# A change to a kernel

A Trainium2 kernel in raw Bass. Each change is traced through the code before it is run; then its result is given, and at the end why.

## The inputs

From the reference program:

~~~python
kernel_name = 'mk_pixart_resid_d1_seqx_r4_2f8f26'
~~~

The reference program's inputs, by name, type and shape:

~~~text
x: float32 [2, 1024, 256]
ctx_1024: float32 [2, 154, 256]
condB_tau: float32 [2]
fside_BxS2_0: float32 [2, 154]
L0_xcond_Wq: float32 [256, 256]
L0_xcond_bq: float32 [256]
L0_xcond_Wk: float32 [256, 256]
L0_xcond_bk: float32 [256]
L0_xcond_Wv: float32 [256, 256]
L0_xcond_bv: float32 [256]
L0_xcond_Wo: float32 [256, 256]
L0_xcond_bo: float32 [256]
L0_ffn_router_w: float32 [256, 8]
L0_ffn_router_b: float32 [8]
L0_ffn_w1: float32 [8, 256, 2048]
L0_ffn_b1: float32 [8, 2048]
L0_ffn_w2: float32 [8, 1024, 256]
L0_ffn_b2: float32 [8, 256]
~~~

## The kernel

This version passes the check below. Parts that the changes do not touch are left out, as marked.

~~~python
from contextlib import ExitStack
import numpy as np
import concourse.bass as bass
from concourse import mybir
ALU = mybir.AluOpType
ACT = mybir.ActivationFunctionType
AX_X = mybir.AxisListType.X
F32 = mybir.dt.float32
BF16 = mybir.dt.bfloat16
I32 = mybir.dt.int32
U32 = mybir.dt.uint32
P = 128
BATCH, SEQ, DIM = 2, 1024, 256
HEADS, HDIM = 16, 16
CTX = 154
CTX_PAD = 160
HEAD_ROWS = 128
REST = CTX - HEAD_ROWS
EXPERTS, HIDDEN = 8, 1024
EPS = 1e-5
SCALE = HDIM ** -0.5
TOKENS = BATCH * SEQ
TILES = TOKENS // P
CHUNK = 512
CHUNKS = TOKENS // CHUNK
CHUNKS_LAST = CHUNKS - 1
TPC = CHUNK // P
KD = DIM // P
GROUPS = HEADS // 4
SLOT_TILES = TOKENS // P + EXPERTS - 1
QUARTERS = 4
HQ = HIDDEN // QUARTERS
KH = HQ // P
HIDDEN_BLOCKS = 2 * KH
BANK = 512
Q_PARTS = (0, 0, 0, 1, 1, 2)
K_PARTS = (0, 1, 2, 0, 1, 0)
SPLIT = len(Q_PARTS) * HDIM
STACK = SPLIT + 3
STACK_T = STACK + 3
HEADS_PER_BANK = BANK // CTX
HALF_BANKS = -(-(HEADS // KD) // HEADS_PER_BANK)
SCORE_BANKS = KD * HALF_BANKS
UNITS_PER_GROUP = 5
UNITS = GROUPS * UNITS_PER_GROUP
EXPERT_W = KD * 2 * HQ + KH * DIM
EARLY_EXPERTS = 2
MAX_AT = ((-1, 20), (0, 1))
UNIT_AT = 3
OUT_PERIOD = 4
TURN_O, NORMALISE, TURN_ON, COPY_ON, PROJECT, RESIDUAL, NORM2, TURN_X2, COPY_X2, ROUTE, LOGITS = 2, 3, 4, 5, 5, 6, 8, 10, 11, 12, 13
STATS1_AT = {2: (-1, 1), 3: (0, 2)}
NORM1_AT = {2: (-1, 5), 3: (0, 6)}
Q_AT = {1: (-1, 2), 2: (-1, 11), 3: (0, 9)}
TURN_X, PROJECT_0, PROJECT_1, LESS_HIGH_0, LESS_HIGH_1, LESS_MID_0, LESS_MID_1 = 0, 2, 4, 5, 6, 8, 9
HALF = HEADS // KD
PAIRS = len(Q_PARTS)
PROBS = 6
WARM_UPS = 20
BUSY_BEFORE_O, BUSY_BEFORE_FIRST, BUSY_BEFORE_RANK = 5, 8, 4
BUSY_BEFORE_REST, BUSY_BEFORE_ROOMS, BUSY_BEFORE_FFN = 6, 3, 18
GATHERS = 4
RING = 3
ROUND_AT = 1.5 * 2.0 ** 30
MAX_TILES = TOKENS // P
ARGMAX_AT = {0: (CHUNKS_LAST, 2), 1: (CHUNKS_LAST, 6)}
RANK_AT = {0: (CHUNKS_LAST, 3), 1: (CHUNKS_LAST, 7)}
PLACE_AT = {0: (CHUNKS_LAST, 4), 1: (CHUNKS_LAST, 8)}
def constants():
    p = np.arange(P)
    parts = {
        "ident": np.eye(P),
        "rest_rows": ((p[:, None] // 32 == np.arange(4)[None, :]) & (p[:, None] % 32 < REST)) * 1.0,
        "upper": (p[:, None] < p[None, :]) * 1.0,
        "minus_lane": np.tile(-p, (P, 1)),
        "first_expert": np.tile(EXPERTS - np.arange(EXPERTS), (P, 1)),
        "room_rounded": np.tile(ROUND_AT + P * p, (P, 1)),
        "token_number": P * np.arange(TILES)[None, :] + p[:, None] + 1,
        "slot_start": np.tile(P * np.arange(SLOT_TILES), (P, 1)),
        "room_start": np.tile(TOKENS * np.arange(EXPERTS), (P, 1)),
        "of_expert": (p[:, None] // MAX_TILES == np.arange(EXPERTS)[None, :]) * 1.0,
        "within_room": P * (p % MAX_TILES)[:, None],
        "one8": np.ones((P, EXPERTS)),
        "spare_row": 1 + TOKENS + np.stack([np.tile(p[:, None], (1, SLOT_TILES)),
                                            P * np.arange(SLOT_TILES)[None, :] + p[:, None]], axis=1).reshape(P, -1),
        "carry": np.tile((np.arange(EXPERTS * TILES) % TILES > 0) * 1.0, (P, 1)),
    }
    at, spans = 0, {}
    for name, a in parts.items():
        spans[name] = (at, at + a.shape[1])
        at += a.shape[1]
    return np.concatenate([np.asarray(a, np.float32) for a in parts.values()], axis=1), spans
CONSTANTS, SPANS = constants()
FIRST_CONSTANTS = SPANS["rest_rows"][1]
def build(nc, x, ctx_t, tau, delta, wq, bq, wk, bk, wv, bv, wo, bo, rw, rb, weights, b1, b2, const, ones, minus_ones, out,
          q_parts, k_parts, d_parts, rows):
    ctx = ExitStack()
    early = ExitStack()
    with ctx:
        def sb(name, shape, dt=F32, stack=ctx):
            return stack.enter_context(nc.sbuf_tensor(name, shape, dt))
        def bank(name):
            return ctx.enter_context(nc.psum_tensor(name, [P, BANK], F32))
        def sem(name):
            return ctx.enter_context(nc.semaphore(name))
        consts = sb("consts", [P, CONSTANTS.shape[1]])
        slot_row = sb("slot_row", [P, 2, SLOT_TILES], U32)
        tile_expert = sb("tile_expert", [1, SLOT_TILES], I32)
        def const_of(name):
            return consts[:, SPANS[name][0]:SPANS[name][1]]
        ident = const_of("ident")
        warm = sb("warm", [P, CHUNK], BF16)
        ident_b = sb("ident_b", [P, P], BF16)[:, :]
        b1_sb = sb("b1_sb", [P, QUARTERS * EXPERTS, HIDDEN_BLOCKS])
        sb("first_experts", [P, EARLY_EXPERTS * EXPERT_W], stack=early)
        q_stack = sb("q_stack", [P, 3, HEADS, CHUNK], BF16, early)
        xn = sb("xn", [P, 2, TPC, DIM], stack=early)
        xn_t = sb("xn_t", [P, KD, CHUNK], stack=early)
        q_split = sb("q_split", [P, 2, KD, 3, CHUNK], BF16, early)
        k_stack = sb("k_stack", [P, BATCH, HEADS, CTX_PAD], BF16, early)
        wq_by_digit = sb("wq_by_digit", [P, KD, DIM], stack=early)
        minus_ident_b = sb("minus_ident_b", [P, P], BF16, early)
        row_max = sb("row_max", [P, 2, KD, TPC, HALF], stack=early)
        max_rest = sb("max_rest", [P, KD, TPC, HALF], stack=early)
        max_split = sb("max_split", [P, KD, TPC, 3, HALF], BF16, early)
        max_t = sb("max_t", [P, KD, CHUNK], BF16, early)
        v_main = sb("v_main", [P, BATCH, HEADS, 32], stack=early)
        v_rest = sb("v_rest", [P, BATCH, GROUPS, 4, 32], stack=early)
        x_sb = sb("x_sb", [P, TILES, DIM], stack=early)
        row_buf = sb("row_buf", [P, TPC, 2 * DIM], stack=early)
        bo_sb = sb("bo_sb", [P, DIM], stack=early)
        wo_sb = sb("wo_sb", [P, KD, DIM], stack=early)
        rw_sb = sb("rw_sb", [P, KD, EXPERTS], stack=early)
        rb_sb = sb("rb_sb", [P, EXPERTS], stack=early)
        bq_sb = sb("bq_sb", [P, KD], stack=early)
        bk_sb = sb("bk_sb", [P, KD], stack=early)
        bv_sb = sb("bv_sb", [P, DIM], stack=early)
        tau_sb = sb("tau_sb", [P, BATCH], stack=early)
        stats1 = sb("stats1", [P, TILES, 6], stack=early)
        mv1 = sb("mv1", [P, TILES, 2], stack=early)
        var1 = sb("var1", [P, TILES], stack=early)
        rstd1 = sb("rstd1", [P, TILES], stack=early)
        stats2 = sb("stats2", [P, TILES, 6], stack=early)
        mv2 = sb("mv2", [P, TILES, 2], stack=early)
        var2 = sb("var2", [P, TILES], stack=early)
        rstd2 = sb("rstd2", [P, TILES], stack=early)
        sigmoid_of = sb("sigmoid_of", [P, 1], stack=early)
        minus_half = sb("minus_half", [P, TPC], stack=early)
        logits = sb("logits", [P, TILES, EXPERTS], stack=early)
        upper_b = sb("upper_b", [P, P], BF16, early)
        ones_b = sb("ones_b", [P, P], BF16, early)
        setup = early.enter_context(ExitStack())
        q_rest = sb("q_rest", [P, KD, CHUNK], stack=setup)
        wq_sb = sb("wq_sb", [P, KD, DIM], stack=setup)
        wk_sb = sb("wk_sb", [P, KD, DIM], stack=setup)
        wk_by_digit = sb("wk_by_digit", [P, KD, DIM], stack=setup)
        wv_sb = sb("wv_sb", [P, KD, DIM], stack=setup)
        v_tmp = sb("v_tmp", [P, BATCH, 2, DIM], stack=setup)
        ctx_sb = sb("ctx_sb", [P, KD, BATCH, CTX_PAD], stack=setup)
        k_full = sb("k_full", [P, BATCH, KD, CTX_PAD], stack=setup)
        k_rest = sb("k_rest", [P, BATCH, KD, CTX_PAD], stack=setup)
        k_split = sb("k_split", [P, BATCH, KD, 3, CTX_PAD], BF16, setup)
        delta_sb = sb("delta_sb", [BATCH, CTX], stack=setup)
        delta_rest = sb("delta_rest", [BATCH, CTX], stack=setup)
        delta_split = sb("delta_split", [BATCH, 3, CTX], BF16, setup)
        setup.close()
        probs = sb("probs", [P, PROBS, CHUNK], stack=early)
        attn_t = sb("attn_t", [P, 2, GROUPS, CHUNK], stack=early)
        inverse = sb("inverse", [P, TPC, HEADS], stack=early)
        attn = sb("attn", [P, TPC, DIM], stack=early)
        attn_nt = sb("attn_nt", [P, TPC, KD, P], stack=early)
        x2n_t = sb("x2n_t", [P, TPC, KD, P], stack=early)
        best = sb("best", [P, TILES], stack=early)
        key = sb("key", [P, TPC, EXPERTS], stack=early)
        onehot_b = sb("onehot_b", [P, TILES, EXPERTS], BF16, early)
        before = sb("before", [P, CHUNKS, EXPERTS], BF16, early)
        chunk_count = sb("chunk_count", [P, EXPERTS], stack=early)
        place = sb("place", [P, TPC, EXPERTS], stack=early)
        slot = sb("slot", [P, TILES], stack=early)
        room = sb("room", [P, TILES], stack=early)
        slot_lane = sb("slot_lane", [P, TILES], stack=early)
        room_hot = sb("room_hot", [P, TILES, P], stack=early)
        token_at = sb("token_at", [P, TILES, P], stack=early)
        first_tokens = sb("first_tokens", [P, P], stack=early)
        room_tokens = sb("room_tokens", [P, P], stack=early)
        rounded = sb("rounded", [P, EXPERTS], stack=early)
        last_slot = sb("last_slot", [P, EXPERTS], stack=early)
        span_of = sb("span_of", [P, 2, EXPERTS], stack=early)
        room_span = sb("room_span", [P, 2], stack=early)
        room_slot = sb("room_slot", [P, 1], stack=early)
# ... lines 191 to 206 left out
        banks = [bank(f"bank{n}") for n in range(8)]
        score_ps, st_ps, o_ps, work_ps = banks[0:2], banks[2:4], banks[4:6], banks[6:8]
        h_ps, y_ps, xin_ps = banks[0:3], banks[3:6], banks[6:8]
        s_ident = sem("s_ident")
# ... lines 211 to 247 left out
        xt_ready = sem("xt_ready")
        xt_copied = sem("xt_copied")
# ... lines 250 to 310 left out
        def stack_slot(c):
            return (c + 2) % 3
        def route_due(c, i, table):
            return [chunk for chunk, at in table.items() if (c, i) == at]
        def out_ps(t):
            n = t % TPC if t >= TILES - TPC else 0
            return (work_ps, score_ps, st_ps, o_ps)[n]
        def slot_used(sem_of, engine, n, j):
            if j < RING:
                back = j + SLOT_TILES - max(i for i in range(SLOT_TILES) if i % RING == j)
            else:
                back = RING
            if not isinstance(n, int) or n >= back:
                engine.wait_ge(sem_of, n - back + 1)
        STEPS = SCORE_BANKS * TPC
        SCHEDULE = [(c, i) for c in range(-1, CHUNKS) for i in range(STEPS)] + [(CHUNKS, 0), (CHUNKS, 1)]
        def due(c, i, step):
            chunk, n = divmod(STEPS * (c - 1) + i - step, STEPS)
            return [TPC * chunk + n // OUT_PERIOD] if 0 <= chunk < CHUNKS - 1 and n in range(0, TPC * OUT_PERIOD, OUT_PERIOD) else []
        def score_bank(c, i):
            return (score_ps + st_ps)[i % 4] if c == 0 else score_ps[i % 2]
        def unit_due(c, i, lag):
            chunk, unit = divmod(STEPS * c + i - UNIT_AT - lag, STEPS)
            return [(chunk, unit)] if 0 <= chunk < CHUNKS and unit < UNITS else []
        def q_due(c, i, step):
            return [chunk for chunk, at in Q_AT.items() if STEPS * c + i == STEPS * at[0] + at[1] + step]
        def ln_due(c, i, table):
            return [chunk for chunk, at in table.items() if (c, i) == at]
        def q_ps(c):
            return o_ps if c == 2 else work_ps
        def max_due(c, i):
            return [(c - at[0], m) for m, at in enumerate(MAX_AT) if i == at[1] and 0 <= c - at[0] < CHUNKS]
        def stack_at(h):
            return KD * (h % HALF) + h // HALF
        def score_step(i):
            bank_of, t = divmod(i, TPC)
            m, n = divmod(bank_of, HALF_BANKS)
            first = HEADS_PER_BANK * n
            return t, m, first, min(HEADS_PER_BANK, HALF - first)
        def by_digit(w, m):
            return w[:, :, P * m:P * (m + 1)].rearrange("p k (h d) -> p k d h", d=HDIM)
        @block.sync
        def _(sp):
            def load_x(c):
                sp.dma_start(x_sb[:, TPC * c:TPC * (c + 1), :],
                             x[CHUNK * c:CHUNK * (c + 1), :].rearrange("(t p) d -> p t d", p=P)).then_inc(s_x[c], 16)
# ... lines 357 to 364 left out
            def q_rows(c, n):
                return q_stack[n:SPLIT:PAIRS, stack_slot(c), :, :]
            def load_first_q(m):
                for n, part in enumerate(Q_PARTS):
                    if part == 0:
                        continue
                    if n == Q_PARTS.index(1):
                        sp.wait_ge(first_mid, m + 1)
                    if n == Q_PARTS.index(2):
                        sp.wait_ge(first_low, m + 1)
                    sp.dma_start(q_rows(0, n)[:, m::KD, :], q_split[:, 0, m, part, :]).then_inc(first_q_loaded[m], 16)
# ... lines 376 to 386 left out
            def load_k(b):
                sp.wait_ge(k_split_done, b + 1)
                for n, part in enumerate(K_PARTS):
                    sp.dma_start(k_stack[n:SPLIT:PAIRS, b, :, 0:CTX], k_split[:, b, :, part, 0:CTX]).then_inc(k_loaded[b], 16)
            def load_d(b):
                src = d_parts[b].rearrange("w (o s) -> w o s", o=1).to_broadcast([3, HEADS, CTX])
                sp.dma_start(k_stack[SPLIT:STACK, b, :, 0:CTX], src).then_inc(k_loaded[b], 16)
            def store_rows(t):
                sp.wait_ge(ln2_done, t + 1)
                sp.dma_start(rows[P * t:P * (t + 1), :], row_buf[:, t % TPC, :]).then_inc(rows_stored[t % TPC], 16)
            def load_experts(q, first, last):
                for e in range(first, last):
                    sp.dma_start(w_sb[:, (q % 2) * EXPERTS + e, :], weights[q, :, e, :]).then_inc(s_quarter[q], 16)
# ... lines 400 to 462 left out
            def power(var, rstd, mv, t0, n, signal):
                pool.tensor_scalar(var[:, t0:t0 + n], mv[:, t0:t0 + n, 1], EPS, None, ALU.add).then_inc(pool_step, 1)
                count[0] += 1
                pool.wait_ge(pool_step, count[0])
                pool.tensor_tensor(rstd[:, t0:t0 + n], var[:, t0:t0 + n], minus_half[:, 0:n],
                                   ALU.pow).then_inc(signal, 1)
            count = [0]
            def power1(c):
                pool.wait_ge(ln1_stats, c + 1)
                if c == 0:
                    pool.wait_ge(pool_ready, 2)
                power(var1, rstd1, mv1, TPC * c, TPC, rstd1_done)
            def add_bo(c):
                pool.wait_ge(ln1_done, c + 1)
                if c == 0:
                    pool.wait_ge(s_bo, 16)
                at = x_sb[:, TPC * c:TPC * (c + 1), :]
                pool.tensor_tensor(at, at, bo_sb[:, :].rearrange("p (o n) -> p o n", o=1).to_broadcast([P, TPC, DIM]),
                                   ALU.add).then_inc(x_biased, 1)
            def power2(t):
                pool.wait_ge(ln2_stats, t + 1)
                power(var2, rstd2, mv2, t, 1, rstd2_done)
            def load_ones(c, signal):
                for row in range(SPLIT, STACK):
                    pool.dma_start(q_stack[row:row + 1, stack_slot(c), :, :],
                                   ones[row - SPLIT:row - SPLIT + 1, :].rearrange("o (h s) -> o h s", s=CHUNK)).then_inc(signal, 16)
            def load_minus_ones():
                for row in range(STACK, STACK_T):
                    pool.dma_start(k_stack[row:row + 1, :, :, :].rearrange("o b h s -> o (b h) s"),
                                   minus_ones[row - STACK:row - STACK + 1, :].rearrange("o (h s) -> o h s", s=CTX_PAD)
                                   ).then_inc(minus_loaded, 16)
# ... lines 494 to 496 left out
            pool.wait_ge(s_v_inputs, 32)
            pool.wait_ge(s_ident, 16)
            pool.wait_ge(pool_ready, 5)
            mask = const_of("rest_rows")
            wide = mask.rearrange("p (o j q) -> p o j q", o=1, q=1).to_broadcast([P, GROUPS, 4, HDIM])
            for b in range(BATCH):
                pool.wait_ge(v_copied, b + 1)
                pool.tensor_tensor(v_main[:, b, :, 0:HDIM], v_tmp[:, b, 0, :].rearrange("p (h d) -> p h d", d=HDIM),
                                   bv_sb[:, :].rearrange("p (h d) -> p h d", d=HDIM), ALU.add).then_inc(v_done, 1)
                pool.tensor_tensor(v_tmp[:, b, 1, :], v_tmp[:, b, 1, :], bv_sb[:, :], ALU.add).then_inc(v_biased, 1)
                pool.wait_ge(v_biased, b + 1)
                pool.tensor_tensor(v_rest[:, b, :, :, 0:HDIM],
                                   v_tmp[:, b, 1, :].rearrange("p (g j d) -> p g j d", g=GROUPS, j=4), wide,
                                   ALU.mult).then_inc(v_done, 1)
                pool.tensor_copy(v_rest[:, b, :, :, HDIM],
                                 mask.rearrange("p (o j) -> p o j", o=1).to_broadcast([P, GROUPS, 4])).then_inc(v_done, 1)
            pool.memset(v_main[:, :, :, HDIM:HDIM + 1], 1.0).then_inc(v_done, 1)
            def split_k1(out, *ins):
                pool.wait_ge(k1_step, split_k1.done)
                split_k1.done += 1
                if len(ins) == 1:
                    return pool.tensor_copy(out, ins[0])
                return pool.tensor_tensor(out, ins[0], ins[1], ALU.subtract)
            split_k1.done = 0
            k1 = [k_split[:, 1, :, part, :] for part in range(3)]
            pool.wait_ge(k_full_done, KD)
            split_k1(k1[0], k_full[:, 1, :, :]).then_inc(k1_step, 1)
            split_k1(k_rest[:, 1, :, :], k_full[:, 1, :, :], k1[0]).then_inc(k1_step, 1)
            split_k1(k1[1], k_rest[:, 1, :, :]).then_inc(k1_step, 1)
            split_k1(k1[2], k_rest[:, 1, :, :], k1[1]).then_inc(k_split_done, 1)
            for c, i in SCHEDULE:
                for t in due(c, i, RESIDUAL):
                    power2(t)
                for chunk in ln_due(c, i, STATS1_AT):
                    power1(chunk)
                if (c, i) == (-1, 3):
                    load_minus_ones()
                    load_ones(1, ones_loaded)
                    load_ones(2, ones_loaded)
                if (c, i) == (-1, 9):
                    add_bo(0)
                    add_bo(1)
                if (c, i) == (0, 8):
                    add_bo(2)
                if (c, i) == (0, 14):
                    add_bo(3)
            for t in range(TILES - TPC, TILES):
                power2(t)
            pool.wait_ge(routed, 2)
            pool.wait_ge(zeros_stored, 16)
            for n in range(TPC):
                pool.wait_ge(rows_stored[n], 16 * CHUNKS)
            def gather(j):
                if j >= GATHERS:
                    pool.wait_ge(xin_ready, j - GATHERS + 1)
                    pool.wait_ge(y_started, j - GATHERS + 1)
                pool.indirect_dma_start(slot_in[:, j % GATHERS, :], None, rows,
                                        bass.IndirectOffsetOnAxis(slot_row[:, 0, j:j + 1], 0)).then_inc(gathered[j % GATHERS], 16)
            for j in range(GATHERS):
                gather(j)
            pool.wait_ge(s_biases, 32)
            for j in range(SLOT_TILES):
                expert = pool.value_load(tile_expert[0:1, j:j + 1], min_val=0, max_val=EXPERTS - 1)
                pool.wait_ge(gathered[j % GATHERS], 16 * (j // GATHERS + 1))
                pool.tensor_tensor(y_acc[:, j, :], slot_in[:, j % GATHERS, DIM:2 * DIM],
                                   b2_sb[:, bass.ds(expert, 1), :].rearrange("p o n -> p (o n)"),
                                   ALU.add).then_inc(y_started, 1)
                if j + GATHERS < SLOT_TILES:
                    gather(j + GATHERS)
            for j in range(SLOT_TILES):
                pool.wait_ge(y_added, SLOT_TILES * (QUARTERS - 1) + j + 1)
                pool.indirect_dma_start(out, bass.IndirectOffsetOnAxis(slot_row[:, 1, j:j + 1], 0), y_acc[:, j, :],
                                        None).then_inc(s_out, 16)
            pool.wait_ge(s_out, 16 * SLOT_TILES)
        @block.tensor
        def _(pe):
            def keep_busy(n, ps):
                for _ in range(n):
                    pe.matmul(ps[:, :], warm[:, 0:P], warm[:, :], start=True, stop=True)
            pe.wait_ge(warm_ready, 1)
            keep_busy(WARM_UPS, st_ps[0])
            def turn_x(c):
                pe.wait_ge(ln1_done, c + 1)
                if c == 1:
                    pe.wait_ge(q_rest_done, KD)
                if c == 2:
                    pe.wait_ge(k_full_done, KD)
                if c == 3:
                    pe.wait_ge(q_low, KD)
                    pe.wait_ge(mt_copied, KD)
                for k in range(KD):
                    for t in range(TPC):
                        ins = pe.transpose(q_ps(c)[k][:, P * t:P * (t + 1)], xn[:, c % 2, t, P * k:P * (k + 1)], ident)
                    ins.then_inc(xt_ready, 1)
            def project_q(c, m):
                pe.wait_ge(xt_copied, KD * (c + 1))
                if c == 0:
                    pe.wait_ge(wq_ready, KD)
                for k in range(KD):
                    ins = pe.matmul(q_ps(c)[m][:, :], wq_by_digit[:, k, P * m:P * (m + 1)], xn_t[:, k, :],
                                    start=(k == 0), stop=(k == KD - 1))
                ins.then_inc(q_ready, 1)
            def less(c, m, part):
                if part == 0:
                    pe.wait_ge(q_high, KD * c + m + 1)
                    pe.wait_ge(minus_ready, 1)
                else:
                    pe.wait_ge(q_mid, KD * (c - 1) + m + 1)
                pe.matmul(q_ps(c)[m][:, :], minus_ident_b[:, :], q_split[:, c % 2, m, part, :], start=False, stop=True,
                          skip_group_check=True).then_inc(q_less, 1)
            def scores(c, i):
                n = STEPS * c + i
                if n == 0:
                    pe.wait_ge(pool_ready, 5)
                    pe.wait_ge(ones_first, 48)
                if c == 1 and i == 0:
                    pe.wait_ge(ones_loaded, 96)
                if i == 0 and c in (0, 2):
                    pe.wait_ge(k_loaded[c // 2], 16 * (PAIRS + 1))
                if c == 0 and i % (TPC * HALF_BANKS) == 0:
                    pe.wait_ge(first_q_loaded[i // (TPC * HALF_BANKS)], 16 * PAIRS)
                if c > 0 and i == 0:
                    pe.wait_ge(q_loaded[c], 16 * PAIRS)
                if n == 2:
                    pe.wait_ge(v_copied, BATCH)
                if c == 0 and n >= 4:
                    pe.wait_ge(max_done, n - 3)
                if c > 0:
                    pe.wait_ge(max_done, n - 1)
                t, m, first, heads = score_step(i)
                for n in range(heads):
                    at = KD * (first + n) + m
                    ins = pe.matmul(score_bank(c, i)[:, CTX * n:CTX * (n + 1)],
                                    q_stack[0:STACK, stack_slot(c), at, P * t:P * (t + 1)],
                                    k_stack[0:STACK, c // 2, at, 0:CTX], start=True, stop=True)
                ins.then_inc(score_ready, 1)
            def turn_max(c, m):
                pe.wait_ge(max_parts, KD * c + m + 1)
                pe.wait_ge(ident_ready, 1)
                phase = c + MAX_AT[m][0]
                if KD * c + m > 0:
                    pe.wait_ge(mt_copied, KD * c + m)
                pe.wait_ge(q_low, KD * (CHUNKS - 1 if c >= 1 else 1))
                if m == 0 and phase >= 1:
                    pe.wait_ge(on_copied, TPC * phase)
                    pe.wait_ge(x2t_copied, TPC * phase - 1)
                if m == 1 and phase >= 2:
                    pe.wait_ge(x2t_copied, TPC * (phase - 1))
                turned = work_ps[1][0:3 * HALF, 0:CHUNK // 2].bitcast(BF16)
                for t in range(TPC):
                    ins = pe.transpose(turned[:, P * t:P * (t + 1)],
                                       max_split[:, m, t, :, :].rearrange("p w h -> p (w h)"), ident_b)
                ins.then_inc(mt_ready, 1)
            def scores_t(c, u):
                n = UNITS * c + u
                if n == 0:
                    pe.wait_ge(v_done, 3 * BATCH + 1)
                    pe.wait_ge(minus_loaded, 48)
                if u % (UNITS // KD) == 0:
                    pe.wait_ge(max_loaded[u // (UNITS // KD)], 16 * (c + 1))
                if n >= 2:
                    pe.wait_ge(probs_ready, n - 1)
                g, j = u // UNITS_PER_GROUP, u % UNITS_PER_GROUP - 1
                if j < 0:
                    for j in range(4):
                        ins = pe.matmul(st_ps[n % 2][32 * j:32 * j + 32, :],
                                        k_stack[0:STACK_T, c // 2, stack_at(4 * g + j), HEAD_ROWS:CTX_PAD],
                                        q_stack[0:STACK_T, stack_slot(c), stack_at(4 * g + j), :], start=True, stop=True)
                else:
                    ins = pe.matmul(st_ps[n % 2][:, :], k_stack[0:STACK_T, c // 2, stack_at(4 * g + j), 0:HEAD_ROWS],
                                    q_stack[0:STACK_T, stack_slot(c), stack_at(4 * g + j), :], start=True, stop=True)
                ins.then_inc(st_ready, 1)
            def values_rest(c, g):
                group = GROUPS * c + g
                pe.wait_ge(probs_ready, UNITS_PER_GROUP * group + 1)
                if group == 0:
                    pe.wait_ge(q_low, KD * 2)
                if group >= 2:
                    pe.wait_ge(o_copied, group - 1)
                pe.matmul(o_ps[group % 2][:, :], v_rest[:, c // 2, g, :, :].rearrange("p j n -> p (j n)"),
                          probs[:, UNITS_PER_GROUP * group % PROBS, :], start=True, stop=False,
                          skip_group_check=True).then_inc(pv_done, 1)
            def values(c, g):
                group = GROUPS * c + g
                n = UNITS_PER_GROUP * group + 1
                pe.wait_ge(probs_ready, n + 4)
                for j in range(4):
                    pe.matmul(o_ps[group % 2][32 * j:32 * j + 32, :], v_main[:, c // 2, 4 * g + j, :],
                              probs[:, (n + j) % PROBS, :], start=False, stop=True,
                              skip_group_check=True).then_inc(pv_done, 1)
            def rank(c, ps):
                pe.wait_ge(onehot_done, c + 1)
                pe.wait_ge(before_done, c + 1)
                if c == 0:
                    pe.wait_ge(max_done, STEPS * CHUNKS)
                if c == 1:
                    pe.wait_ge(rank_read, 1)
                if c == 2:
                    pe.wait_ge(on_ready, TILES)
                def all_tiles(ap, n):
                    return ap.rearrange("p (o e) -> p o e", o=1).to_broadcast([P, n, EXPERTS])
                ranks = ps[:, 0:TPC * EXPERTS]
                if c == CHUNKS - 1:
                    totals = ps[:, TPC * EXPERTS:(TPC + 1) * EXPERTS]
                    pe.matmul(totals, ones_b[:, :], before[:, c, :], start=True, stop=False)
                    for t in range(TPC):
                        pe.matmul(totals, ones_b[:, :], onehot_b[:, TPC * c + t, :], start=False, stop=(t == TPC - 1))
                pe.matmul(ranks, upper_b[:, :], onehot_b[:, TPC * c:TPC * (c + 1), :].rearrange("p t e -> p (t e)"),
                          start=True, stop=False)
                for t in range(TPC - 1):
                    pe.matmul(ranks[:, EXPERTS * (t + 1):].rearrange("p (t e) -> p t e", e=EXPERTS), ones_b[:, :],
                              all_tiles(onehot_b[:, TPC * c + t, :], TPC - 1 - t), start=False, stop=False)
                pe.matmul(ranks.rearrange("p (t e) -> p t e", e=EXPERTS), ones_b[:, :], all_tiles(before[:, c, :], TPC),
                          start=False, stop=True).then_inc(rank_ready, 1)
            def collect(first, last, ps, signal):
                for t in range(first, last):
                    pe.wait_ge(hots_done, t + 1)
                    ins = pe.matmul(ps[:, 0:P], room_hot[:, t, :], token_at[:, t, :], start=(t == first), stop=(t == last - 1))
                ins.then_inc(signal, 1)
            def turn_o(t):
                c = t // TPC
                pe.wait_ge(o_copied, GROUPS * (c + 1))
                if t > 0 and t % TPC == 0:
                    pe.wait_ge(logits_done, t)
                elif t > 0 and c < CHUNKS - 1:
                    pe.wait_ge(x2_done, t)
                if c == CHUNKS - 1:
                    pe.wait_ge(rank_read, CHUNKS - 2)
                    pe.wait_ge(max_done, STEPS * CHUNKS)
                    pe.wait_ge(probs_ready, UNITS * CHUNKS)
                pe.wait_ge(q_low, KD * (CHUNKS - 1))
                for g in range(GROUPS):
                    ins = pe.transpose(out_ps(t)[0][:, P * g:P * (g + 1)],
                                       attn_t[:, c % 2, g, P * (t % TPC):P * (t % TPC + 1)], ident)
                ins.then_inc(o_turned, 1)
            def turn_on(t):
                pe.wait_ge(on_ready, t + 1)
                if t > 0 and t % TPC == 0:
                    pe.wait_ge(x2t_copied, t)
                elif t % TPC >= 2 and t < TILES - TPC:
                    pe.wait_ge(x2t_copied, t - 1)
                pe.wait_ge(mt_copied, min(KD * (t // TPC + 2), KD * CHUNKS))
                for k in range(KD):
                    ins = pe.transpose(out_ps(t)[1][:, P * k:P * (k + 1)], attn[:, t % TPC, P * k:P * (k + 1)], ident)
                ins.then_inc(on_turned, 1)
            def project_out(t):
                pe.wait_ge(on_copied, t + 1)
                if t % TPC >= 2 and t < TILES - TPC:
                    pe.wait_ge(logits_done, t - 1)
                if t == TILES - 1:
                    pe.wait_ge(rank_read, CHUNKS - 1)
                if t == 0:
                    pe.wait_ge(s_out_weights, 48)
                for k in range(KD):
                    ins = pe.matmul(out_ps(t)[0][:, 0:DIM], attn_nt[:, t % TPC, k, :], wo_sb[:, k, :],
                                    start=(k == 0), stop=(k == KD - 1))
                ins.then_inc(proj_ready, 1)
            def turn_x2(t):
                pe.wait_ge(ln2_done, t + 1)
                if t % TPC == TPC - 1:
                    pe.wait_ge(mt_copied, min(KD * (t // TPC + 2) + 1, KD * CHUNKS))
                if t % TPC < TPC - 1 and t < TILES - TPC:
                    pe.wait_ge(on_copied, t + 2)
                if t == TILES - 1:
                    pe.wait_ge(first_copied, 1)
                for k in range(KD):
                    ins = pe.transpose(out_ps(t)[1][:, P * k:P * (k + 1)], row_buf[:, t % TPC, P * k:P * (k + 1)], ident)
                ins.then_inc(x2t_ready, 1)
            def route(t):
                pe.wait_ge(x2t_copied, t + 1)
                if t % TPC < TPC - 2 and t < TILES - TPC:
                    pe.wait_ge(on_ready, t + 3)
                elif t < TILES - TPC:
                    pe.wait_ge(x2_done, TPC * (t // TPC + 1))
                    pe.wait_ge(logits_done, t)
                else:
                    pe.wait_ge(x2_done, t + 1)
                for k in range(KD):
                    ins = pe.matmul(out_ps(t)[0][:, 0:EXPERTS], x2n_t[:, t % TPC, k, :], rw_sb[:, k, :],
                                    start=(k == 0), stop=(k == KD - 1))
                ins.then_inc(logits_ready, 1)
            def project_k(b, ps):
                for m in range(KD):
                    for k in range(KD):
                        ins = pe.matmul(ps[m][:, 0:CTX_PAD], wk_by_digit[:, k, P * m:P * (m + 1)], ctx_sb[:, k, b, :],
                                        start=(k == 0), stop=(k == KD - 1))
                    ins.then_inc(k_ready, 1)
            pe.wait_ge(s_ident, 16)
            turn_x(0)
            pe.wait_ge(wk_ready, KD)
            project_k(0, score_ps)
            for m in range(KD):
                project_q(0, m)
            project_k(1, o_ps)
            pe.wait_ge(s_v_inputs, 32)
            for b in range(BATCH):
                for k in range(KD):
                    ins = pe.matmul(st_ps[b][:, 0:DIM], ctx_sb[:, k, b, 0:HEAD_ROWS], wv_sb[:, k, :],
                                    start=(k == 0), stop=(k == KD - 1))
                for j in range(4):
                    for k in range(KD):
                        ins = pe.matmul(st_ps[b][32 * j:32 * j + 32, DIM:2 * DIM], ctx_sb[:, k, b, HEAD_ROWS:CTX_PAD],
                                        wv_sb[:, k, :], start=(k == 0), stop=(k == KD - 1))
                ins.then_inc(v_ready, 1)
            pe.wait_ge(k_split_done, 1)
            for c, i in SCHEDULE:
                for at, do in ((TURN_X, turn_x), (PROJECT_0, lambda chunk: project_q(chunk, 0)),
                               (PROJECT_1, lambda chunk: project_q(chunk, 1)),
                               (LESS_HIGH_0, lambda chunk: less(chunk, 0, 0)), (LESS_HIGH_1, lambda chunk: less(chunk, 1, 0)),
                               (LESS_MID_0, lambda chunk: less(chunk, 0, 1)), (LESS_MID_1, lambda chunk: less(chunk, 1, 1))):
                    for chunk in q_due(c, i, at):
                        do(chunk)
                if c + 1 < CHUNKS:
                    scores(c + 1, i)
                for chunk, unit in unit_due(c, i, 0):
                    scores_t(chunk, unit)
                for chunk, unit in unit_due(c, i, 1):
                    if unit % UNITS_PER_GROUP == 0:
                        values_rest(chunk, unit // UNITS_PER_GROUP)
                    if unit % UNITS_PER_GROUP == UNITS_PER_GROUP - 1:
                        values(chunk, unit // UNITS_PER_GROUP)
                for chunk in route_due(c, i, RANK_AT):
                    rank(chunk, score_ps[0])
                for chunk, m in max_due(c, i):
                    turn_max(chunk, m)
                for at, step in ((ROUTE, route), (TURN_O, turn_o), (PROJECT, project_out), (TURN_X2, turn_x2),
                                 (TURN_ON, turn_on)):
                    for t in due(c, i, at):
                        step(t)
            pe.wait_ge(max_done, STEPS * CHUNKS)
            pe.wait_ge(rank_read, CHUNKS - 2)
            keep_busy(BUSY_BEFORE_O, score_ps[1])
            for step in (turn_o, turn_on):
                for t in range(TILES - TPC, TILES):
                    step(t)
            for t in range(TILES - TPC, TILES):
                if t == TILES - 1:
                    rank(CHUNKS - 2, out_ps(t)[0])
                project_out(t)
            pe.wait_ge(on_copied, TILES)
            keep_busy(BUSY_BEFORE_FIRST, score_ps[1])
            collect(0, TILES - TPC, out_ps(TILES - 1)[1], first_ready)
            for step in (turn_x2, route):
                for t in range(TILES - TPC, TILES):
                    step(t)
            keep_busy(BUSY_BEFORE_RANK, o_ps[1])
            rank(CHUNKS - 1, score_ps[0])
            keep_busy(BUSY_BEFORE_REST, o_ps[1])
            collect(TILES - TPC, TILES, work_ps[1], rest_ready)
            keep_busy(BUSY_BEFORE_ROOMS, o_ps[1])
            pe.wait_ge(rooms_done, 2)
            pe.matmul(st_ps[0][:, 0:SLOT_TILES], room_tokens[:, :], room_to_slot[:, :], start=True,
                      stop=True).then_inc(info_ready, 1)
            keep_busy(BUSY_BEFORE_FFN, o_ps[1])
            experts = [None] * SLOT_TILES
            def load_expert(j):
                experts[j] = pe.value_load(tile_expert[0:1, j:j + 1], min_val=0, max_val=EXPERTS - 1)
            def turn_in(j):
                pe.wait_ge(gathered[j % GATHERS], 16 * (j // GATHERS + 1))
                if j >= 2:
                    pe.wait_ge(xin_copied, j - 1)
                for k in range(KD):
                    ins = pe.transpose(xin_ps[j % 2][:, P * k:P * (k + 1)], slot_in[:, j % GATHERS, P * k:P * (k + 1)], ident)
                ins.then_inc(xin_ready, 1)
            def up(n, j):
                slot_used(biased, pe, n, j)
                pe.wait_ge(w1_moved, n + 1)
                for m in range(HIDDEN_BLOCKS):
                    for k in range(KD):
                        ins = pe.matmul(h_ps[j % RING][:, P * m:P * (m + 1)], w1_now[:, j % RING, k, P * m:P * (m + 1)],
                                        slot_xt[:, j, k, :], start=(k == 0), stop=(k == KD - 1))
                ins.then_inc(h_ready, 1)
            def down(n, j, buffer):
                slot_used(y_added, pe, n, j)
                pe.wait_ge(u_ready, n + 1)
                for k in range(KH):
                    at = KD * 2 * HQ + k * DIM
                    ins = pe.matmul(y_ps[j % RING][:, 0:DIM], act_ut[:, j % RING, k, :],
                                    w_sb[:, bass.ds(buffer + experts[j], 1), at:at + DIM].rearrange("p o n -> p (o n)"),
                                    start=(k == 0), stop=(k == KH - 1))
                ins.then_inc(y_ready, 1)
            pe.wait_ge(routed, 2)
            load_expert(0)
            turn_in(0)
            turn_in(1)
            for j in range(SLOT_TILES):
                pe.wait_ge(xin_copied, j + 1)
                up(j, j)
                if j + 1 < SLOT_TILES:
                    load_expert(j + 1)
                if j + 2 < SLOT_TILES:
                    turn_in(j + 2)
                if j >= 2:
                    down(j - 2, j - 2, 0)
            with pe.Fori(1, QUARTERS, 1) as q:
                buffer = pe.snap((q % 2) * EXPERTS)
                other = pe.snap(((q + 1) % 2) * EXPERTS)
                for j in range(SLOT_TILES):
                    n = SLOT_TILES * q + j
                    up(n, j)
                    down(n - 2, (j - 2) % SLOT_TILES, buffer if j >= 2 else other)
            n = SLOT_TILES * QUARTERS
            for back in (2, 1):
                down(n - back, SLOT_TILES - back, ((QUARTERS - 1) % 2) * EXPERTS)
        @block.scalar
        def _(act):
            def copy_xt(c):
                for k in range(KD):
                    act.wait_ge(xt_ready, KD * c + k + 1)
                    if c >= 1 and k == 0:
                        act.wait_ge(q_ready, KD * c)
                    act.activation(xn_t[:, k, :], q_ps(c)[k][:, :], ACT.Copy).then_inc(xt_copied, 1)
            def q_part(c, m, part):
                return act.activation(q_split[:, c % 2, m, part, :], q_ps(c)[m][:, :], ACT.Identity, bias=bq_sb[:, m:m + 1])
            def q_highs(c, m):
                act.wait_ge(q_ready, KD * c + m + 1)
                if c == 0:
                    act.wait_ge(s_q_bias, 16)
                if c == 2:
                    act.wait_ge(first_q_loaded[m], 16 * PAIRS)
                if c == 3:
                    act.wait_ge(q_loaded[1], 16 * PAIRS)
                q_part(c, m, 0).then_inc(q_high, 1)
            def q_mids(c, m):
                act.wait_ge(q_less, 2 * KD * (c - 1) + m + 1)
                q_part(c, m, 1).then_inc(q_mid, 1)
            def q_lows(c, m):
                act.wait_ge(q_less, 2 * KD * (c - 1) + KD + m + 1)
                q_part(c, m, 2).then_inc(q_low, 1)
            def load_first_high(m, pairs):
                act.wait_ge(q_high, m + 1)
                for n, part in enumerate(Q_PARTS):
                    if n in pairs:
                        act.dma_start(q_stack[n:SPLIT:PAIRS, stack_slot(0), m::KD, :],
                                      q_split[:, 0, m, 0, :]).then_inc(first_q_loaded[m], 16)
            def copy_max(c, m):
                act.wait_ge(mt_ready, KD * c + m + 1)
                if c >= 1:
                    act.wait_ge(max_loaded[m], 16 * c)
                act.activation(max_t[0:3 * HALF, m, :], work_ps[1][0:3 * HALF, 0:CHUNK // 2].bitcast(BF16),
                               ACT.Copy).then_inc(mt_copied, 1)
            def load_max(c, m):
                act.wait_ge(mt_copied, KD * c + m + 1)
                act.dma_start(q_stack[STACK:STACK_T, stack_slot(c), m::KD, :],
                              max_t[0:3 * HALF, m, :]).then_inc(max_loaded[m], 16)
            def exps(c, u):
                n = UNITS * c + u
                act.wait_ge(st_ready, n + 1)
                if n >= PROBS:
                    act.wait_ge(pv_done, n - PROBS + 1)
                act.activation(probs[:, n % PROBS, :], st_ps[n % 2][:, :], ACT.Exp, scale=SCALE).then_inc(probs_ready, 1)
            def copy_o(c, g):
                group = GROUPS * c + g
                act.wait_ge(pv_done, UNITS_PER_GROUP * (group + 1))
                if c >= 2:
                    act.wait_ge(o_turned, TPC * (c - 1))
                act.activation(attn_t[:, c % 2, g, :], o_ps[group % 2][:, :], ACT.Copy).then_inc(o_copied, 1)
            def copy_on(t):
                act.wait_ge(on_turned, t + 1)
                if t >= TPC:
                    act.wait_ge(proj_ready, t - TPC + 1)
                act.activation(attn_nt[:, t % TPC, :, :].rearrange("p k n -> p (k n)"), out_ps(t)[1][:, 0:DIM],
                               ACT.Copy).then_inc(on_copied, 1)
            def copy_x2(t):
                act.wait_ge(x2t_ready, t + 1)
                if t >= TPC:
                    act.wait_ge(logits_ready, t - TPC + 1)
                act.activation(x2n_t[:, t % TPC, :, :].rearrange("p k n -> p (k n)"), out_ps(t)[1][:, 0:DIM],
                               ACT.Copy).then_inc(x2t_copied, 1)
# ... lines 966 to 1011 left out
            def copy_in(j):
                act.wait_ge(xin_ready, j + 1)
                act.activation(slot_xt[:, j, :, :].rearrange("p k n -> p (k n)"), xin_ps[j % 2][:, 0:DIM],
                               ACT.Copy).then_inc(xin_copied, 1)
            def move_w1(n, j, buffer):
                slot_used(h_ready, act, n, j)
                act.activation(w1_now[:, j % RING, :, :].rearrange("p k n -> p (k n)"),
                               w_sb[:, bass.ds(buffer + experts[j], 1), 0:KD * 2 * HQ].rearrange("p o n -> p (o n)"),
                               ACT.Copy).then_inc(w1_moved, 1)
            def gates(n, j):
                slot_used(u_ready, act, n, j)
                act.wait_ge(biased, n + 1)
                act.activation(gate[:, j % RING, :, :], hidden[:, j % RING, KH:2 * KH, :], ACT.Sigmoid).then_inc(gate_ready, 1)
            def load_expert(j):
                experts[j] = act.value_load(tile_expert[0:1, j:j + 1], min_val=0, max_val=EXPERTS - 1)
# ... lines 1027 to 1055 left out
        def _(dve):
            count = [0]
            def step(ins):
                ins.then_inc(dve_step, 1)
                count[0] += 1
            def settle():
                dve.wait_ge(dve_step, count[0])
            def split3(full, rest, high, mid, low, signal):
                settle()
                step(dve.tensor_copy(high, full))
                settle()
                step(dve.tensor_tensor(rest, full, high, ALU.subtract))
                settle()
                step(dve.tensor_copy(mid, rest))
                settle()
                dve.tensor_tensor(low, rest, mid, ALU.subtract).then_inc(signal, 1)
            def stats1_of(c):
                dve.wait_ge(s_x[c], 16)
                for t in range(TPC * c, TPC * (c + 1)):
                    step(dve.bn_stats(stats1[:, t, :], x_sb[:, t, :]))
                settle()
                for t in range(TPC * c, TPC * (c + 1)):
                    ins = dve.bn_aggr(mv1[:, t, :], stats1[:, t, :])
                ins.then_inc(ln1_stats, 1)
            def norm1(c):
                dve.wait_ge(rstd1_done, c + 1)
                if c >= 2:
                    dve.wait_ge(xt_ready, KD * (c - 1))
                for t in range(TPC):
                    n = TPC * c + t
                    ins = dve.tensor_scalar(xn[:, c % 2, t, :], x_sb[:, n, :], mv1[:, n, 0:1], rstd1[:, n:n + 1],
                                            ALU.subtract, ALU.mult)
                ins.then_inc(ln1_done, 1)
            def rest_of_first_q(m):
                dve.wait_ge(q_high, m + 1)
                dve.scalar_tensor_tensor(q_rest[:, m, :], work_ps[m][:, :], bq_sb[:, m:m + 1], q_split[:, 0, m, 0, :],
                                         ALU.add, ALU.subtract).then_inc(q_rest_done, 1)
                dve.wait_ge(q_rest_done, m + 1)
                dve.tensor_copy(q_split[:, 0, m, 1, :], q_rest[:, m, :]).then_inc(first_mid, 1)
                dve.wait_ge(first_mid, m + 1)
                dve.tensor_tensor(q_split[:, 0, m, 2, :], q_rest[:, m, :], q_split[:, 0, m, 1, :],
                                  ALU.subtract).then_inc(first_low, 1)
# ... lines 1098 to 1106 left out
            def split_k0():
                split3(k_full[:, 0, :, :], k_rest[:, 0, :, :], k_split[:, 0, :, 0, :], k_split[:, 0, :, 1, :],
                       k_split[:, 0, :, 2, :], k_split_done)
# ... lines 1110 to 1113 left out
            dve.wait_ge(s_k_bias, 32)
            scale_k(0, score_ps)
            split_k0()
            dve.wait_ge(s_q_bias, 16)
# ... lines 1118 to 1122 left out
            norm1(1)
            scale_k(1, o_ps)
            dve.wait_ge(s_ident, 16)
            dve.tensor_scalar(minus_ident_b[:, :], ident, -1.0, None, ALU.mult).then_inc(minus_ready, 1)
# ... lines 1127 to 1132 left out
            def maxes(c, i):
                n = STEPS * c + i
                t, m, first, k = score_step(i)
                dve.wait_ge(score_ready, n + 1)
                dve.tensor_reduce(row_max[:, c % 2, m, t, first:first + k],
                                  score_bank(c, i)[:, 0:k * CTX].rearrange("p (h s) -> p h s", s=CTX), AX_X,
                                  ALU.max).then_inc(max_done, 1)
            def split_max(c, m):
                dve.wait_ge(max_done, STEPS * c + STEPS // KD * (m + 1))
                if c >= 1:
                    dve.wait_ge(mt_ready, KD * (c - 1) + m + 1)
                split3(row_max[:, c % 2, m, :, :], max_rest[:, m, :, :], max_split[:, m, :, 0, :], max_split[:, m, :, 1, :],
                       max_split[:, m, :, 2, :], max_parts)
# ... lines 1146 to 1165 left out
            def stats2_of(t):
                dve.wait_ge(x2_done, t + 1)
                step(dve.bn_stats(stats2[:, t, :], row_buf[:, t % TPC, DIM:2 * DIM]))
                settle()
                dve.bn_aggr(mv2[:, t, :], stats2[:, t, :]).then_inc(ln2_stats, 1)
            def norm2(t):
                dve.wait_ge(rstd2_done, t + 1)
                dve.tensor_scalar(row_buf[:, t % TPC, 0:DIM], row_buf[:, t % TPC, DIM:2 * DIM], mv2[:, t, 0:1],
                                  rstd2[:, t:t + 1], ALU.subtract, ALU.mult).then_inc(ln2_done, 1)
            def logits_of(t):
                dve.wait_ge(logits_ready, t + 1)
                if t == 0:
                    dve.wait_ge(s_out_weights, 48)
                dve.tensor_tensor(logits[:, t, :], out_ps(t)[0][:, 0:EXPERTS], rb_sb[:, :], ALU.add).then_inc(logits_done, 1)
            def wide_e(ap):
                return ap.rearrange("p (t o) -> p t o", o=1).to_broadcast([P, TPC, EXPERTS])
            def row_e(ap):
                return ap.rearrange("p (o e) -> p o e", o=1).to_broadcast([P, TPC, EXPERTS])
# ... lines 1184 to 1196 left out
            def count_before(c):
                dve.wait_ge(onehot_done, c)
                step(dve.tensor_reduce(chunk_count[:, :], onehot_b[:, TPC * (c - 1):TPC * c, :].rearrange("p t e -> p e t"),
                                       AX_X, ALU.add))
                settle()
                if c == 1:
                    dve.wait_ge(before_done, 1)
                dve.tensor_tensor(before[:, c, :], before[:, c - 1, :], chunk_count[:, :], ALU.add).then_inc(before_done, 1)
# ... lines 1205 to 1215 left out
            def hots_of(c):
                settle()
                for t in range(TPC * c, TPC * (c + 1)):
                    dve.tensor_scalar(room_hot[:, t, :], const_of("room_rounded"), room[:, t:t + 1], None, ALU.is_equal)
                    dve.tensor_scalar(token_at[:, t, :], const_of("minus_lane"), slot_lane[:, t:t + 1],
                                      const_of("token_number")[:, t:t + 1], ALU.is_equal, ALU.mult).then_inc(hots_done, 1)
            for c, i in SCHEDULE:
# ... lines 1223 to 1234 left out
                for chunk in route_due(c, i, PLACE_AT):
                    place_of(chunk, score_ps[0])
                    hots_of(chunk)
                for chunk in ln_due(c, i, STATS1_AT):
# ... lines 1239 to 1255 left out
            argmax(CHUNKS - 1)
            place_of(CHUNKS - 1, score_ps[0])
            hots_of(CHUNKS - 1)
            totals = score_ps[0][:, TPC * EXPERTS:(TPC + 1) * EXPERTS]
            step(dve.tensor_scalar(rounded[:, :], totals, (P - 1) / 2, ROUND_AT, ALU.add, ALU.add))
            settle()
# ... lines 1262 to 1291 left out
            def both(ap):
                return ap.rearrange("p (o j) -> p o j", o=1).to_broadcast([P, 2, SLOT_TILES])
# ... lines 1294 to 1303 left out
            def bias(n, j, first):
                slot_used(u_ready, dve, n, j)
                dve.wait_ge(h_ready, n + 1)
                b1_now = b1_sb[:, bass.ds(first + experts[j], 1), :].rearrange("p o (m n) -> p (o m) n", n=1)
                dve.tensor_tensor(hidden[:, j % RING, :, :], h_ps[j % RING][:, :].rearrange("p (m n) -> p m n", n=P),
                                  b1_now.to_broadcast([P, HIDDEN_BLOCKS, P]), ALU.add).then_inc(biased, 1)
            def gated(n, j):
                slot_used(y_ready, dve, n, j)
                dve.wait_ge(gate_ready, n + 1)
                dve.tensor_tensor(act_ut[:, j % RING, :, :], hidden[:, j % RING, 0:KH, :], gate[:, j % RING, :, :],
                                  ALU.mult).then_inc(u_ready, 1)
            def add_y(n, j):
                dve.wait_ge(y_ready, n + 1)
                if isinstance(n, int) and n < SLOT_TILES:
                    dve.wait_ge(y_started, j + 1)
                dve.tensor_tensor(y_acc[:, j, :], y_ps[j % RING][:, 0:DIM], y_acc[:, j, :], ALU.add).then_inc(y_added, 1)
# ... lines 1320 to 1343 left out
def kernel(**inputs):
# ... lines 1345 to 1351 left out
    arrays = {
# ... lines 1353 to 1366 left out
        "minus_ones": np.tile(np.where(np.arange(CTX_PAD) < CTX, -1.0, 0.0).astype(mybir.dt.np(BF16)),
# ... lines 1368 to 1371 left out
    for name, value in arrays.items():
        value = np.ascontiguousarray(value)
        feeds[f"in_{name}_dram"] = value
        args.append(nc.dram_tensor(f"in_{name}_dram", value.shape, mybir.dt.from_np(value.dtype), kind="ExternalInput").ap())
    args.append(nc.dram_tensor("out_dram", (TOKENS + P * SLOT_TILES, DIM), F32, kind="ExternalOutput").ap())
    args.append(nc.dram_tensor("q_parts", (CHUNKS, DIM, 3, CHUNK), BF16).ap())
    args.append(nc.dram_tensor("k_parts", (BATCH, DIM, 3, CTX_PAD), BF16).ap())
    args.append(nc.dram_tensor("d_parts", (BATCH, 3, CTX), BF16).ap())
    args.append(nc.dram_tensor("rows", (TOKENS + P, 2 * DIM), F32).ap())
# ... lines 1381 to 1384 left out
~~~

## The check

Each version is built for the chip and then run in the instruction-level simulator with its race detector on. The run must end, and the outputs must be finite and agree with the reference within bounds. A version can fail by a data race, a semaphore race, a deadlock, NaN or inf, wrong values, a read of memory that it has not written, or a refusal by the build. The simulator fills memory that was never written with NaN and refuses most reads of bytes that still belong to an earlier tile.

## Change 1, to the kernel above

~~~diff
--- before.py
+++ after.py
@@ -57,6 +57,7 @@
 PAIRS = len(Q_PARTS)
 PROBS = 6
 WARM_UPS = 20
+BUSY_BEFORE_SCORES, BUSY_FROM = 14, 4
 BUSY_BEFORE_O, BUSY_BEFORE_FIRST, BUSY_BEFORE_RANK = 5, 8, 4
 BUSY_BEFORE_REST, BUSY_BEFORE_ROOMS, BUSY_BEFORE_FFN = 6, 3, 18
 GATHERS = 4
@@ -799,6 +800,7 @@
                                         wv_sb[:, k, :], start=(k == 0), stop=(k == KD - 1))
                 ins.then_inc(v_ready, 1)
             pe.wait_ge(k_split_done, 1)
+            keep_busy(BUSY_BEFORE_SCORES, score_ps[1])
             for c, i in SCHEDULE:
                 for at, do in ((TURN_X, turn_x), (PROJECT_0, lambda chunk: project_q(chunk, 0)),
                                (PROJECT_1, lambda chunk: project_q(chunk, 1)),
@@ -808,6 +810,8 @@
                         do(chunk)
                 if c + 1 < CHUNKS:
                     scores(c + 1, i)
+                if c == -1 and i >= BUSY_FROM:
+                    keep_busy(1, o_ps[1])
                 for chunk, unit in unit_due(c, i, 0):
                     scores_t(chunk, unit)
                 for chunk, unit in unit_due(c, i, 1):
~~~

### Trace

1. Hunks in diff order.
   - Constants: `BUSY_BEFORE_SCORES, BUSY_FROM = 14, 4`.
   - Before the schedule: `keep_busy(BUSY_BEFORE_SCORES, score_ps[1])`, 14 PE matmuls of 512 columns into bank 1, after `pe.wait_ge(k_split_done, 1)`.
   - Inside the schedule: `if c == -1 and i >= BUSY_FROM: keep_busy(1, o_ps[1])`, one matmul into bank 5 per trip, after `scores(c + 1, i)`. No semaphore is added.

2. Names and operands. `keep_busy` issues `pe.matmul(ps[:, :], warm[:, 0:P], warm[:, :], start=True, stop=True)`. `warm` is [128, 512] bf16, so the output is 512 fp32 columns, exactly one 2 KiB bank. `pe.wait_ge(warm_ready, 1)` precedes the first warm-up, so the operand is written by then. Legal.

3. Trip counts. `HEADS_PER_BANK` = 512 // 154 = 3, `HALF_BANKS` = ceil(8 / 3) = 3, `SCORE_BANKS` = 6, so `STEPS` = 24. The new line in the loop runs for i = 4 to 23 of c = -1, which is 20 matmuls into bank 5.

4. Can the 14 matmuls meet a reader of bank 1? Its earlier content is `project_k(0, score_ps)`, consumed by `scale_k(0, score_ps)` on the vector engine. The body of `scale_k` is left out. `split_k0()` follows it there, opens with `settle()`, and takes `k_full[:, 0, :, :]`; its last instruction signals `k_split_done`. The Pool increment of the same semaphore stands behind `pool.wait_ge(k_full_done, KD)`. Afterwards `scores(0, 1)` writes bank 1 with `start=True`, from PE, whose matmuls run in program order; the first vector read there waits on `score_ready`. The passing code writes bank 1 after the same PE wait, though behind the waits of `scores(0, 0)` as well. Nothing found.

5. Can bank 5 at i = 4 meet `scale_k(1, o_ps)`? At n = 4 `scores` runs `pe.wait_ge(max_done, n - 3)`, which is max_done >= 1. The first `maxes` stands in the vector queue behind `scale_k(1, o_ps)`; that queue is strict FIFO, and the reduce's increment comes at its completion. The choice of 4 for `BUSY_FROM` fits this wait. Trips i = 4 to 10 then overwrite bank 5 when its K projection has been consumed.

6. Who else uses bank 5 during c = -1? `q_ps(c)` returns `o_ps if c == 2 else work_ps`, and `o_ps` is `banks[4:6]`. `Q_AT[2]` is (-1, 11), so `turn_x(2)` runs at i = 11, `project_q(2, 0)` at 13, `project_q(2, 1)` at 15, and the `less` calls for chunk 2 at 16, 17, 19 and 20. Chunk 1 starts at (-1, 2) in `work_ps`, away from this bank. Chunk 2 lies inside the new range.

7. Trip i = 11 by hand. `turn_x(2)` transposes four tiles into `o_ps[1]` for k = 1 and increments `xt_ready` to 6. `scores(0, 11)` waits for max_done >= 8, a vector count. Then the new matmul overwrites all 512 columns of bank 5. The reader is the scalar engine: `act.wait_ge(xt_ready, KD * c + k + 1)`, 6, then `act.activation(xn_t[:, k, :], q_ps(c)[k][:, :], ACT.Copy).then_inc(xt_copied, 1)`.

8. Does any line hold the new matmul behind that copy? The PE wait on it is `pe.wait_ge(xt_copied, KD * (c + 1))`, 6, in `project_q(2, 0)` at i = 13. The matmuls of i = 11 and i = 12 are issued before it. The wait at i = 12, `first_q_loaded[1]`, concerns chunk 0's loads, and max_done counts only vector work. The PE write and the scalar read of bank 5 are therefore unordered. The Trainium skill's PSUM page says that two engines on one bank and quadrant at once collide rather than being arbitrated.

9. Later trips. At i = 15 `project_q(2, 1)` leaves Q in bank 5 and signals `q_ready`; the new matmul follows at once, while `q_highs(2, 1)` on the scalar engine waits on that very count to read the bank. At i = 16 it happens again, and `less(2, 1, 0)` at 17 accumulates with `start=False` onto the bank. Its wait on `q_high` comes after the two overwrites. The same overlap recurs around `q_mids` and `q_lows`, and the accumulated remainder is destroyed too.

10. Weighing. Bank 1 is covered by `k_split_done`, and bank 5 through i = 10 by max_done. From i = 11 the new matmul overwrites chunk 2's live transposes, then its projection, with no wait on the scalar reader. The missing order holds on every schedule. Wrong Q values for chunk 2 would follow, but the race detector should meet the unordered pair on bank 5 first. The forecast is a data race.

Verdict before the run: it fails with a data race (chance of passing: 3 in 100).

### Result

The version failed with a data race.

~~~text
PsumBankConflict: PSUM bank conflict (core 0): Activation READ(bank5) and the earlier PE WRITE(bank5) both use PSUM bank 5, partitions 0-31, and nothing orders them: the earlier instruction is PE instruction #142 and engine Activation is only synchronized with PE instructions through #134.
Prior Instruction I-1131 :  PE Matmult out=[dt.float32@bank5_set:[[512, 128], [1, 512]]] in=[dt.bfloat16@warm_set:[[512, 128], [1, 512]], dt.bfloat16@warm_set:[[512, 128], [1, 128]]] start_tensor_calc=True stop_tensor_calc=True tile_size=(128, 128) tile_position=(0, 0) 
Current Instruction I-4185 : ACT Activation wait:S[xt_ready]>=6 out=[dt.float32@xn_t_set+512:[[1024, 128], [1, 512]]] in=[dt.float32@bank5_set:[[512, 128], [1, 512]], 0, 1, 0] func=ActivationFunctionType.Copy  update:S[xt_copied]++1
~~~

## Trying a fix

Steps 7 and 8 found this fault: PE #142 is the filler in bank 5, and the scalar copy waiting for xt_ready>=6 is ordered only through PE #134. A repair must give all 20 fillers a bank already released to PE, including those step 9 names.

~~~diff
--- before.py
+++ after.py
@@ -625,4 +625,6 @@
                 if c > 0:
                     pe.wait_ge(max_done, n - 1)
+                if c == 0 and i >= BUSY_FROM:
+                    keep_busy(1, score_bank(c, i))
                 t, m, first, heads = score_step(i)
                 for n in range(heads):
@@ -811,6 +813,4 @@
                 if c + 1 < CHUNKS:
                     scores(c + 1, i)
-                if c == -1 and i >= BUSY_FROM:
-                    keep_busy(1, o_ps[1])
                 for chunk, unit in unit_due(c, i, 0):
                     scores_t(chunk, unit)
~~~

Each filler now follows the wait max_done >= n - 3, which releases the same one of four banks from the reduce of step n - 4. The real scores then overwrite the columns with start=True before score_ready rises. The count stays 20, no wait is added, and bank 5 gets no filler in the schedule. The remaining risk is the unchanged group of 14 in bank 1, whose order rests partly on the left-out scale_k; that risk looks small. Chance of passing: 93 in 100.

The patched version passed the check.

The run confirms that the check passes with the 20 fillers in the score banks and 14 still in bank 1; it was not run on a chip. The patch cures the fault and adds no wait. It gives up the fillers' place after each score group: they now stand behind the `max_done` wait and ahead of the scores. The forecast's remark on bank 1 rests partly on the left-out `scale_k`, as it says itself.

## Why change 1 failed

The deciding rule, on the Trainium skill's PSUM page, is that two engines on one bank and quadrant must be ordered. Before the change PE wrote nothing to bank 5 between `turn_x(2)` and `project_q(2, 1)`, and the `xt_copied` wait in `project_q(2, 0)` stood between them.

A chip would be harmed (not run): the skill page gives an error and wrong reads.

The trace in hindsight. The forecast of a data race was right, and steps 7 and 8 decided it. Recounted: 24 steps, 20 added trips, `max_done` >= 1 at n = 4 and >= 8 at n = 11.

Step 4 rested on `scale_k`, and step 5 on the call to `maxes`; both are left out. The patched version keeps the 14 matmuls into bank 1 and passes, so step 4's doubt is settled for the simulator. The first report concerns chunk 2's copy, which fits step 5. The later overlaps in step 9 were not reached; the patched version lacks them.

To carry over. When filler matmuls are added to a PSUM bank across a range of schedule trips, list every use of that bank in the range through its aliases, here `q_ps(2)` being `o_ps`. For each trip, find the PE wait that covers the bank's last reader.
